# A change to a kernel

A Trainium2 kernel in raw Bass. Each change is traced through the code before it is run; then its result is given, and at the end why.

## The inputs

From the reference program:

~~~python
kernel_name = 'mk_flamingo_gated_d1_seqx_r4_b92c81'
~~~

The reference program's inputs, by name, type and shape:

~~~text
x: float32 [2, 1024, 256]
ctx_1024: float32 [2, 77, 256]
g_xattn: float32 [1]
g_ffn: float32 [1]
L0_xattn_ln_gamma: float32 [256]
L0_xattn_ln_beta: float32 [256]
L0_xattn_w_q: float32 [256, 1024]
L0_xattn_w_kv: float32 [256, 2048]
L0_xattn_w_out: float32 [1024, 256]
L0_xattn_b_out: float32 [256]
L0_xattn_gate: float32 [1]
L0_ffn_clip_x: float32 [1]
L0_ffn_clip_down: float32 [1]
L0_ffn_w_gate: float32 [704, 256]
L0_ffn_w_up: float32 [704, 256]
L0_ffn_w_down: float32 [256, 704]
~~~

## The kernel

This version passes the check below. Parts that the changes do not touch are left out, as marked.

~~~python
import concourse.bass as bass
from concourse import mybir
from contextlib import ExitStack
import numpy as np
def flamingo_gated_cross_attention_then_quantised_ffn(
    nc: bass.Bass,
    x_in: bass.AP,
    ctx_in: bass.AP,
    g_xattn: bass.AP,
    g_ffn: bass.AP,
    ln_gamma: bass.AP,
    ln_beta: bass.AP,
    w_q: bass.AP,
    w_kv: bass.AP,
    w_out: bass.AP,
    b_out: bass.AP,
    gate: bass.AP,
    clip_x: bass.AP,
    clip_down: bass.AP,
    w_gate: bass.AP,
    w_up: bass.AP,
    w_down: bass.AP,
    y_out: bass.AP,
):
    fp32, fp16, bf16 = mybir.dt.float32, mybir.dt.float16, mybir.dt.bfloat16
    ALU = mybir.AluOpType
    ACT = mybir.ActivationFunctionType
    AX = mybir.AxisListType
    P = 128
    B, S, D = x_in.shape
    KEYS = ctx_in.shape[1]
    INNER = w_q.shape[1]
    DH = 64
    H = INNER // DH
    PAIRS = H // 2
    SCALE = float(DH) ** -0.5
    FF = w_gate.shape[0]
    KD = D // P
    TILES = B * S // P
    BT = S // P
    HK = H * KEYS
    EPS = 1e-5
    QMAX = 127.0
    MAGIC = 1.5 * 2.0 ** 23
    HB = [6, 5, 5]
    H0 = [0, 6, 11]
    NB3 = 3
    JB = -(-HK // P)
    JLAST = HK - (JB - 1) * P + 1
    PTB = [4, 4, JB - 8]
    FB = FF // P
    FR = FF - FB * P
    assert FR * 2 == P and JLAST <= P
    ctx = ExitStack()
    with ctx:
        def sb(name, shape, dt):
            return ctx.enter_context(nc.sbuf_tensor(name, shape, dt))
        def sem(name):
            return ctx.enter_context(nc.semaphore(name))
        banks = [ctx.enter_context(nc.psum_tensor(f"bank{i}", [P, 512], fp32)) for i in range(8)]
# ... lines 61 to 65 left out
        M_room = sb("M", [P, 2 * KD * B * HK], fp16)
        M = M_room[:, :].rearrange("p (a i b h k) -> p a i b h k", a=2, i=KD, b=B, h=H)
        VW = sb("VW", [P, B, JB, 2, D], fp16)
        Ssb = sb("Ssb", [P, 2, JB * P], fp32)
        PT = sb("PT", [P, 2, 2, JB, P], fp16)
        wT = sb("wT", [P, FB + 2, 3 * KD, P], bf16)
        wf = sb("wf", [P, FB + 1, 2, D], fp32)
# ... lines 73 to 75 left out
        wmax = sb("wmax", [P, FB + 1, 2], fp32)
        wscale = sb("wscale", [P, FB + 1, 2], fp32)
        winv = sb("winv", [P, FB + 1, 2], fp32)
# ... lines 79 to 97 left out
        small = sb("small", [P, 5], fp32)
        sc = sb("sc", [P, 24], fp32)
        rows = sb("rows", [3 * KD, P], fp32)
        cols = sb("cols", [P, 3 * KD], fp32)
# ... lines 102 to 105 left out
        UNITS = 2 * (2 * FB + 1)
# ... lines 107 to 111 left out
        def carve(n):
            a = area[:, at[0]:at[0] + n]
            at[0] += n
            return a
        wk_sb = carve(KD * INNER).rearrange("p (i n) -> p i n", i=KD)
        wq_sb = carve(KD * INNER).rearrange("p (i n) -> p i n", i=KD)
        wqT = carve(PAIRS * D).rearrange("p (r n) -> p r n", r=PAIRS)
        wv_sb = carve(KD * INNER).rearrange("p (i n) -> p i n", i=KD)
        wo_sb = carve(PAIRS * D).rearrange("p (r n) -> p r n", r=PAIRS)
        kT = carve(PAIRS * B * KEYS).rearrange("p (r n) -> p r n", r=PAIRS)
        vT = carve(PAIRS * B * KEYS).rearrange("p (r n) -> p r n", r=PAIRS)
        ctxT = carve(KD * B * KEYS).rearrange("p (i n) -> p i n", i=KD)
        xt = carve(2 * 512).rearrange("p (a t) -> p a t", a=2)
        VWT = area[:, 0:KD * B * (HK + 1)].rearrange("p (i b n) -> p i b n", i=KD, b=B)
# ... lines 126 to 142 left out
        s_small = sem("small_loaded")
        s_rows = sem("rows_loaded")
# ... lines 145 to 150 left out
        s_wf = sem("w_gate_up_loaded")
        s_wd = sem("w_down_loaded")
        s_ident = sem("identity_made")
        s_const = sem("constants_set")
        s_job = sem("prep_job_done")
        s_read = [sem(f"bank_read{b}") for b in range(8)]
        s_Mhi = sem("M_hi_ready")
        s_vwhi = sem("vw_hi_ready")
# ... lines 159 to 168 left out
        s_wmax = sem("w_max_step")
# ... lines 170 to 182 left out
        s_lo = sem("probsT_lo3")
# ... lines 184 to 234 left out
        KJ = [(0, 3), (3, 6), (6, 8)]
        MJ = [slice(a + e, min(a + 6, H), 2) for a in range(0, H, 6) for e in range(2)]
        J_CTX = 0
        J_K = 1
        J_COL = J_K + len(KJ)
        J_WQ = J_COL + 1
        J_M = J_WQ + 4
        J_X0 = J_M + KD * len(MJ)
        J_V = J_X0 + KD
        J_X1 = J_V + len(KJ)
        J_VT = J_X1 + KD
        J_X2 = J_VT + KD * len(MJ)
        J_X3 = J_X2 + KD
        J_VW = J_X3 + KD
        JOBS = J_VW + B * JB // 2
        J_X = [J_X0, J_X1, J_X2, J_X3]
        bank_of = [n % 8 for n in range(J_V)] + [3 + n % 5 for n in range(J_V, JOBS)]
        def bank(n):
            return banks[bank_of[n]]
        def reads(n):
            return bank_of[:n + 1].count(bank_of[n])
        small_in = [g_xattn, gate, g_ffn, clip_x, clip_down]
        def permuted(n, hs):
            return bank(n)[:, 0:len(range(H)[hs]) * B * KEYS].rearrange("p (h b k) -> p b h k", b=B, k=KEYS)
        PIECES = [[(0, 1), (1, 3), (3, 5)], [(0, 3), (3, 5)], [(0, 3), (3, 5)], [(0, 3), (3, 5)]]
        def unit(n):
            half, q = divmod(n, 2 * FB + 1)
            return half, min(q // 2, FB), q % 2
        def h_dst(n):
            half, f, a = unit(n)
            if f == FB:
                return h_rest[:, 512 * half:512 * half + 512]
            return h_sb[:, f, 1024 * half + 512 * a:1024 * half + 512 * a + 512]
        def pieces():
            out = []
            for cnk in range(4):
                for a, z in PIECES[cnk]:
                    out.append((h_sb[:, a:z, 512 * cnk:512 * cnk + 512], hq[:, cnk % 2, a:z, :], 512 * (z - a)))
                if cnk % 2 == 0:
                    half = cnk // 2
                    out.append((h_rest[:, 512 * half:512 * half + 512], hq_rest[:, half, :], 512))
            return out
        PIECES_BY = [4, 6, 9, 11]
        SECOND = 6
        block = ctx.enter_context(nc.Block())
        @block.sync
        def _(sp):
            x_v = x_in.rearrange("b (t p) d -> p (b t) d", p=P)
            kv_v = w_kv.rearrange("(i p) n -> p i n", p=P)
            def load_x(g):
                sp.dma_start(x_sb[:, 4 * g:4 * g + 4, :], x_v[:, 4 * g:4 * g + 4, :]).then_inc(s_x[g], 16)
            sp.dma_start(ctx_sb, ctx_in.rearrange("b k d -> k b d")).then_inc(s_ctx, 16)
            for q, (a, z) in enumerate(((0, KJ[0][1]), (KJ[0][1], PAIRS))):
                sp.dma_start(wk_sb[:, :, P * a:P * z], kv_v[:, :, P * a:P * z]).then_inc(s_wk[q], 16)
            load_x(0)
            sp.dma_start(wq_sb, w_q.rearrange("(i p) n -> p i n", p=P)).then_inc(s_wq, 16)
            load_x(1)
            sp.dma_start(wv_sb, kv_v[:, :, INNER:2 * INNER]).then_inc(s_wv, 16)
            sp.dma_start(wo_sb, w_out.rearrange("(r p) n -> p r n", p=P)).then_inc(s_wo, 16)
            load_x(2)
            load_x(3)
            for n, w in enumerate((w_gate, w_up)):
                sp.dma_start(wf[:, 0:FB, n, :], w[0:FB * P, :].rearrange("(f p) n -> p f n", p=P)).then_inc(s_wf, 16)
                for half in range(2):
                    sp.dma_start(wf[FR * half:FR * half + FR, FB, n, :], w[FB * P:FF, :]).then_inc(s_wf, 16)
            d_v = w_down.rearrange("(i p) n -> p i n", p=P)
            sp.dma_start(wdf[:, :, 0:FF], d_v).then_inc(s_wd, 16)
            sp.dma_start(wdf[:, :, FF:FF + FR], d_v[:, :, FB * P:FF]).then_inc(s_wd, 16)
            y_v = y_out.rearrange("b (t p) d -> p (b t) d", p=P)
            for g in range(3):
                sp.wait_ge(s_y, 2 * (g + 1))
                sp.dma_start(y_v[:, 4 * g:4 * g + 4, :], y_sb[:, g % 2, :, :]).then_inc(s_store[g], 16)
            for q, s in enumerate((s_y, s_ylast)):
                sp.wait_ge(s, 7 if q == 0 else 1)
                sp.dma_start(y_v[:, 12 + 2 * q:14 + 2 * q, :], y_sb[:, 1, 2 * q:2 * q + 2, :]).then_inc(s_store[3], 16)
            for g in range(4):
                sp.wait_ge(s_store[g], 32 if g == 3 else 16)
        @block.gpsimd
        def _(pool):
# ... lines 314 to 324 left out
            def low(g):
                for i in range(KD):
                    q = KD * g + i
                    dst = xnT[:, :, i, 512 * g:512 * g + 512]
                    pool.wait_ge(s_xhi, q + 1)
                    pool.tensor_tensor(dst[:, 1, :], xt[:, q % 2, :], dst[:, 0, :], ALU.subtract).then_inc(s_xlo, 1)
            def view(a, par, c):
                return a[:, par, H0[c] * KEYS:(H0[c] + HB[c]) * KEYS].rearrange("p (h k) -> p h k", k=KEYS)
            def wide(a, par, c):
                return a[:, par, H0[c]:H0[c] + HB[c]].unsqueeze(2).to_broadcast([P, HB[c], KEYS])
            def normalise(i, par, parts=range(NB3)):
                pool.wait_ge(s_rsum, i + 1)
                for c in parts:
                    v = view(Ssb, par, c)
                    pool.tensor_tensor(v, v, wide(rs, par, c), ALU.mult).then_inc(s_norm, 1)
            def shift(i, par):
                for c in range(NB3):
                    v = view(Ssb, par, c)
                    pool.wait_ge(s_max, 3 * i + c + 1)
                    pool.tensor_tensor(v, v, wide(mx, par, c), ALU.subtract).then_inc(s_sub, 1)
            low(0)
            shift(0, 0)
            low(1)
            normalise(0, 0)
            shift(1, 1)
            low(2)
# ... lines 351 to 368 left out
            for n in range(1, UNITS, 2):
                pool.wait_ge(s_up, n // 2 + 1)
                pool.tensor_tensor(h_dst(n), silu[:, n % 3, :], up_sb[:, n // 2 % 2, :], ALU.mult).then_inc(s_hp, 1)
            for n in range(TILES // 2 - 1):
                pool.wait_ge(s_ot, n + 1)
# ... lines 374 to 376 left out
                                   x_sb[:, 2 * n:2 * n + 2, :], ALU.add).then_inc(s_y, 1)
        @block.scalar
        def _(act):
            for n, a in enumerate((ln_gamma, ln_beta, b_out)):
                act.dma_start(rows[KD * n:KD * n + KD, :], a.rearrange("(i p) -> i p", p=P)).then_inc(s_rows, 16)
            for n, a in enumerate(small_in):
                act.dma_start(small[:, n:n + 1], a.rearrange("(a n) -> a n", a=1).to_broadcast([P, 1]))\
                    .then_inc(s_small, 16)
            def read(n, out, in_, func=ACT.Copy, **kw):
                act.wait_ge(s_job, n + 1)
                return act.activation(out, in_, func, **kw)
            def done(n, ins):
                ins.then_inc(s_read[bank_of[n]], 1)
            def projected(j0, dst, scale):
                for q, (a, z) in enumerate(KJ):
                    n = j0 + q
                    done(n, read(n, dst[:, a:z, :].rearrange("p r n -> p (r n)"),
                                 bank(n)[:, 0:(z - a) * B * KEYS], scale=scale))
            def affine(g):
                for i in range(KD):
                    q = KD * g + i
                    if q >= 2:
                        act.wait_ge(s_xlo, q - 1)
                    n = J_X[g] + i
                    done(n, read(n, xt[:, q % 2, :], bank(n)[:, :], ACT.Identity, scale=cols[:, i:i + 1],
                                 bias=cols[:, KD + i:KD + i + 1]))
            def part(par, c):
                return Ssb[:, par, H0[c] * KEYS:(H0[c] + HB[c]) * KEYS]
            def hi(t, par, first=False):
                for c in range(NB3):
                    act.wait_ge(s_pt, 3 * t + c + 1)
                    if c == 0 and not first:
                        act.wait_ge(s_pv, t - 1)
                    act.activation(PT[:, par, 0, 4 * c:4 * c + PTB[c], :].rearrange("p j t -> p (j t)"),
                                   banks[3 + c][:, 0:PTB[c] * P], ACT.Copy).then_inc(s_hi, 1)
            def copies(i, par, first=False):
                for c in range(NB3):
                    act.wait_ge(s_scores, 3 * i + c + 1)
                    if c == 0 and not first:
                        act.wait_ge(s_pt, 3 * (i - 1))
                    act.activation(part(par, c), banks[c][:, 0:HB[c] * KEYS], ACT.Copy).then_inc(s_copied, 1)
            def exps(i, par, also=None):
                for c in range(NB3):
                    if also is not None and c == NB3 - 1:
                        act.wait_ge(s_wt, also + 1)
                    act.wait_ge(s_sub, 3 * i + c + 1)
                    act.activation(part(par, c), part(par, c), ACT.Exp).then_inc(s_exp, 1)
            done(J_CTX, read(J_CTX, ctxT.rearrange("p i n -> p (i n)"), bank(J_CTX)[:, 0:KD * B * KEYS]))
            projected(J_K, kT, SCALE)
            done(J_COL, read(J_COL, cols[:, :], bank(J_COL)[:, 0:3 * KD]))
            def roots(g):
                act.wait_ge(s_ve1, g + 1)
                act.activation(root[:, 0, 4 * g:4 * g + 4], var_e[:, 0, 4 * g:4 * g + 4], ACT.Sqrt).then_inc(s_root1, 1)
            roots(0)
            for q in range(4):
                n = J_WQ + q
                done(n, read(n, wqT[:, 2 * q:2 * q + 2, :].rearrange("p r n -> p (r n)"), bank(n)[:, :]))
            roots(1)
            for i in range(KD):
                for q, hs in enumerate(MJ):
                    n = J_M + i * len(MJ) + q
                    read(n, M[:, 0, i, :, hs, :], permuted(n, hs)).then_inc(s_Mhi, 1)
            affine(0)
            projected(J_V, vT, 1.0)
            copies(0, 0, True)
            affine(1)
            roots(2)
            roots(3)
            act.wait_ge(s_small, 16 * len(small_in))
            act.activation(sc[:, 0:3], small[:, 0:3], ACT.Tanh).then_inc(s_gate, 1)
            act.activation(sc[:, 3:5], small[:, 3:5], ACT.Exp, scale=-1.0).then_inc(s_gate, 1)
            exps(0, 0)
            copies(1, 1, True)
            for b in range(B):
                act.activation(VWT[:, :, b, HK], cols[:, 2 * KD:3 * KD], ACT.Copy).then_inc(s_bcol, 1)
            for i in range(KD):
                for q, hs in enumerate(MJ):
                    n = J_VT + i * len(MJ) + q
                    dst = VWT[:, i, :, 0:HK].rearrange("p b (h k) -> p b h k", k=KEYS)[:, :, hs, :]
                    done(n, read(n, dst, permuted(n, hs)))
            exps(1, 1)
            affine(2)
            affine(3)
            for q in range(B * JB // 2):
                n = J_VW + q
                b, j = divmod(2 * q, JB)
                src = bank(n)[:, :].rearrange("p (j n) -> p j n", j=2)
                if j + 2 < JB:
                    read(n, VW[:, b, j:j + 2, 0, :], src).then_inc(s_vwhi, 1)
                else:
                    read(n, VW[:, b, j, 0, :], src[:, 0, :])
                    act.activation(VW[0:JLAST, b, j + 1, 0, :], src[0:JLAST, 1, :], ACT.Copy).then_inc(s_vwhi, 1)
            hi(0, 0, True)
            copies(2, 0)
            exps(2, 0)
            hi(1, 1, True)
            copies(3, 1)
            exps(3, 1)
            act.wait_ge(s_wready, 1)
# ... lines 476 to 509 left out
            def spread(g):
                act.wait_ge(s_xqp, g + 1)
                act.activation(xqT[:, :, 512 * g:512 * g + 512],
                               banks[6 + g % 2][:, :].bitcast(bf16).rearrange("p (i t) -> p i t", i=KD),
                               ACT.Copy).then_inc(s_xqT, 1)
# ... lines 515 to 545 left out
        def _(dve):
            steps = {}
            def link(ins, s):
                steps[s.name] = steps.get(s.name, 0) + 1
                ins.then_inc(s, 1)
                dve.wait_ge(s, steps[s.name])
            def newton(n, a, z, done):
                r, w, v = rstd[:, n, a:z], nwt[:, n, a:z], var_e[:, n, a:z]
                link(dve.reciprocal(r, root[:, n, a:z]), s_newton)
                link(dve.tensor_tensor(w, r, r, ALU.mult), s_newton)
                link(dve.tensor_tensor(w, w, v, ALU.mult), s_newton)
                link(dve.tensor_scalar(w, w, -0.5, 1.5, ALU.mult, ALU.add), s_newton)
                dve.tensor_tensor(r, r, w, ALU.mult).then_inc(done, 1)
            def statistics(g):
                dve.wait_ge(s_x[g], 16)
                for t in range(4 * g, 4 * g + 4):
                    ins = dve.bn_stats(st1[:, t, :], x_sb[:, t, :])
                link(ins, s_st1)
                for t in range(4 * g, 4 * g + 4):
                    ins = dve.bn_aggr(mv1[:, t, :], st1[:, t, :])
                link(ins, s_mv1)
                dve.tensor_scalar(var_e[:, 0, 4 * g:4 * g + 4], mv1[:, 4 * g:4 * g + 4, 1], 1.0 + EPS, EPS * EPS,
                                  ALU.mult, ALU.add).then_inc(s_ve1, 1)
            def normalised(g):
                dve.wait_ge(s_root1, g + 1)
                newton(0, 4 * g, 4 * g + 4, s_rstd1)
                dve.wait_ge(s_rstd1, g + 1)
                if g >= 2:
                    dve.wait_ge(s_job, J_X[g - 2] + KD)
                for q in range(4):
                    t = 4 * g + q
                    ins = dve.tensor_scalar(xn[:, g % 2, q, :], x_sb[:, t, :], mv1[:, t, 0:1], rstd[:, 0, t:t + 1],
                                            ALU.subtract, ALU.mult)
                ins.then_inc(s_xn, 1)
            def high(g):
                for i in range(KD):
                    q = KD * g + i
                    n = J_X[g] + i
                    dve.wait_ge(s_read[bank_of[n]], reads(n))
                    dve.tensor_copy(xnT[:, 0, i, 512 * g:512 * g + 512], xt[:, q % 2, :]).then_inc(s_xhi, 1)
            statistics(0)
            normalised(0)
            statistics(1)
            normalised(1)
            for i in range(KD):
                for q, hs in enumerate(MJ):
                    n = J_M + i * len(MJ) + q
                    dve.wait_ge(s_Mhi, i * len(MJ) + q + 1)
                    dve.tensor_tensor(M[:, 1, i, :, hs, :], permuted(n, hs), M[:, 0, i, :, hs, :], ALU.subtract)\
                        .then_inc(s_read[bank_of[n]], 1)
            def lo(t, par, c):
                dve.wait_ge(s_hi, 3 * t + c + 1)
                flat = PT[:, par, :, 4 * c:4 * c + PTB[c], :].rearrange("p a j t -> p a (j t)")
                dve.tensor_tensor(flat[:, 1, :], banks[3 + c][:, 0:PTB[c] * P], flat[:, 0, :], ALU.subtract)\
                    .then_inc(s_lo, 1)
            def heads(par, c):
                return Ssb[:, par, H0[c] * KEYS:(H0[c] + HB[c]) * KEYS].rearrange("p (h k) -> p h k", k=KEYS)
            def maxima(i, par, c):
                dve.wait_ge(s_copied, 3 * i + c + 1)
                dve.tensor_reduce(mx[:, par, H0[c]:H0[c] + HB[c]], heads(par, c), AX.X, ALU.max).then_inc(s_max, 1)
            def sums(i, par):
                for c in range(NB3):
                    dve.wait_ge(s_exp, 3 * i + c + 1)
                    ins = dve.tensor_reduce(sm[:, par, H0[c]:H0[c] + HB[c]], heads(par, c), AX.X, ALU.add)
                ins.then_inc(s_sum, 1)
                dve.wait_ge(s_sum, i + 1)
                dve.reciprocal(rs[:, par, :], sm[:, par, :]).then_inc(s_rsum, 1)
            def largest(t):
                xcs = xc[:, bass.ds(t, 1), :].rearrange("p a n -> p (a n)")
                dve.tensor_reduce(amax[:, bass.ds(t, 1)], xcs, AX.X, ALU.max, apply_absolute_value=True)\
                    .then_inc(s_am, 1)
            def step(i, par, soft=True, low=True, res=True, big=True, bk=6):
                t, tp = i - 3, 1 - par
                if big:
                    dve.wait_ge(s_xc, t)
                if low:
                    for c in range(NB3):
                        lo(i - 2, par, c)
                if res:
                    xs = x_sb[:, bass.ds(t, 1), :].rearrange("p a n -> p (a n)")
                    xcs = xc[:, bass.ds(t, 1), :].rearrange("p a n -> p (a n)")
                    mvt = mv2[:, bass.ds(t, 1), :].rearrange("p a n -> p (a n)")
                    dve.wait_ge(s_pv, t + 1)
                    dve.scalar_tensor_tensor(out=xs, in0=banks[bk][:, 0:D], scalar=sc[:, 5:6], in1=xs,
                                             op0=ALU.mult, op1=ALU.add).then_inc(s_x2, 1)
                if soft:
                    maxima(i, par, 0)
                if res:
                    dve.wait_ge(s_x2, t + 1)
                if soft:
                    maxima(i, par, 1)
                if res:
                    dve.bn_stats(st2[:, tp, :], xs).then_inc(s_bn, 1)
                    dve.wait_ge(s_bn, t + 1)
                if soft:
                    maxima(i, par, 2)
                if res:
                    dve.bn_aggr(mvp[:, tp, :], st2[:, tp, :]).then_inc(s_mv, 1)
                if big:
                    largest(i - 4)
                if res:
                    dve.wait_ge(s_mv, t + 1)
                    dve.tensor_scalar(xcs, xs, mvp[:, tp, 0:1], None, ALU.subtract).then_inc(s_xc, 1)
                    dve.tensor_copy(mvt, mvp[:, tp, :]).then_inc(s_mvc, 1)
                if soft:
                    sums(i, par)
            high(0)
            statistics(2)
            statistics(3)
            normalised(2)
            for c in range(NB3):
                maxima(0, 0, c)
            high(1)
            normalised(3)
            sums(0, 0)
            for c in range(NB3):
                maxima(1, 1, c)
            dve.wait_ge(s_wf, 16 * 6)
            link(dve.tensor_reduce(wmax[:, :, :], wf[:, :, :, :], AX.X, ALU.max, apply_absolute_value=True), s_wmax)
            link(dve.tensor_scalar(wscale[:, :, :], wmax[:, :, :], 1.0 / QMAX, None, ALU.mult), s_wmax)
            link(dve.reciprocal(winv[:, :, :], wscale[:, :, :]), s_wmax)
            high(2)
            sums(1, 1)
            high(3)
            dve.wait_ge(s_gate, 2)
            dve.tensor_tensor(sc[:, 5:6], sc[:, 0:1], sc[:, 1:2], ALU.mult).then_inc(s_tgate, 1)
            dve.tensor_scalar(sc[:, 6:8], sc[:, 3:5], 1.0, None, ALU.add).then_inc(s_tgate, 1)
            dve.wait_ge(s_tgate, 2)
            dve.reciprocal(sc[:, 8:10], sc[:, 6:8]).then_inc(s_tgate, 1)
            for q in range(B * JB // 2):
                n = J_VW + q
                b, j = divmod(2 * q, JB)
                src = bank(n)[:, :].rearrange("p (j n) -> p j n", j=2)
                dve.wait_ge(s_vwhi, q + 1)
                if j + 2 < JB:
                    ins = dve.tensor_tensor(VW[:, b, j:j + 2, 1, :], src, VW[:, b, j:j + 2, 0, :], ALU.subtract)
                else:
                    dve.tensor_tensor(VW[:, b, j, 1, :], src[:, 0, :], VW[:, b, j, 0, :], ALU.subtract)
                    ins = dve.tensor_tensor(VW[0:JLAST, b, j + 1, 1, :], src[0:JLAST, 1, :],
                                            VW[0:JLAST, b, j + 1, 0, :], ALU.subtract)
                ins.then_inc(s_read[bank_of[n]], 1)
            dve.wait_ge(s_wd, 16 * 2)
            link(dve.tensor_reduce(dmax[:, :], wdf[:, :, :], AX.X, ALU.max, apply_absolute_value=True), s_wmax)
            link(dve.tensor_scalar(dscale[:, :], dmax[:, :], 1.0 / QMAX, None, ALU.mult), s_wmax)
            dve.reciprocal(dinv[:, :], dscale[:, :]).then_inc(s_wready, 1)
            dve.wait_ge(s_tgate, 3)
            step(2, 0, res=False, big=False)
            step(3, 1, big=False)
            with dve.Fori(2, TILES // 2) as pair:
                i = dve.snap(pair * 2)
# ... lines 696 to 698 left out
            rs_last = rs[:, 1, H0[2]:H].unsqueeze(2).to_broadcast([P, HB[2], KEYS])
            dve.tensor_tensor(heads(1, 2), heads(1, 2), rs_last, ALU.mult).then_inc(s_norm, 1)
            step(TILES, 0, soft=False)
            step(TILES + 1, 1, soft=False)
            step(TILES + 2, 0, soft=False, low=False, bk=0)
            dve.wait_ge(s_mvc, TILES)
            dve.tensor_scalar(var_e[:, 1, :], mv2[:, :, 1], EPS, None, ALU.add).then_inc(s_ve2, 1)
            dve.wait_ge(s_xc, TILES)
            largest(TILES - 1)
# ... lines 708 to 724 left out
            def integers(g):
                dve.wait_ge(s_xr[g], 1)
                if g >= 2:
                    dve.wait_ge(s_xqp, g - 1)
                dve.tensor_scalar(xq[:, g % 2, :, :], xc[:, 4 * g:4 * g + 4, :], MAGIC + QMAX, MAGIC, ALU.min,
                                  ALU.subtract).then_inc(s_xcl, 1)
                dve.wait_ge(s_xcl, g + 1)
                dve.tensor_scalar(xq[:, g % 2, :, :], xq[:, g % 2, :, :], -QMAX - 1.0, None, ALU.max).then_inc(s_xq, 1)
# ... lines 733 to 735 left out
            def h_max(n):
                if n % 2:
                    dve.wait_ge(s_hp, n // 2 + 1)
                else:
                    dve.wait_ge(s_h, n // 2 + 1)
                dve.tensor_reduce(hm[:, n:n + 1], h_dst(n), AX.X, ALU.max, apply_absolute_value=True).then_inc(s_hm, 1)
# ... lines 742 to 768 left out
            def scaled(n):
                dve.wait_ge(s_dn, n + 1)
                if n >= 2:
                    dve.wait_ge(s_y, n - 1)
                dve.tensor_tensor(otmp[:, n % 2, :, :],
                                  banks[n % 6][:, :].rearrange("p (t n) -> p t n", t=2),
                                  out_row[:, :].unsqueeze(1).to_broadcast([P, 2, D]), ALU.mult).then_inc(s_ot, 1)
# ... lines 776 to 798 left out
        def _(pe):
            def claim(n):
                if reads(n) > 1:
                    pe.wait_ge(s_read[bank_of[n]], reads(n) - 1)
            def was_read(n):
                pe.wait_ge(s_read[bank_of[n]], reads(n))
# ... lines 805 to 811 left out
            ins.then_inc(s_job, 1)
            def project(j0, w):
                for q, (a, z) in enumerate(KJ):
                    n = j0 + q
                    if w is wk_sb and q < 2:
                        pe.wait_ge(s_wk[q], 16)
                    claim(n)
                    for r in range(a, z):
                        for i in range(KD):
                            ins = pe.matmul(bank(n)[:, (r - a) * B * KEYS:(r - a + 1) * B * KEYS],
                                            w[:, i, P * r:P * r + P], ctxT[:, i, :], start=i == 0, stop=i == KD - 1)
                    ins.then_inc(s_job, 1)
            def per_head(j0, left, right):
                for i in range(KD):
                    for q in range(0, len(MJ), 2):
                        n = j0 + i * len(MJ) + q
                        claim(n)
                        claim(n + 1)
                        for k in range(len(range(H)[MJ[q]])):
                            for e in range(2):
                                h = range(H)[MJ[q + e]][k]
                                o = DH * e
                                ins = pe.matmul(bank(n + e)[:, k * B * KEYS:(k + 1) * B * KEYS],
                                                left[o:o + DH, h // 2, P * i:P * i + P], right[o:o + DH, h // 2, :],
                                                start=True, stop=True)
                        ins.then_inc(s_job, 2)
            def transposed_x(g):
                pe.wait_ge(s_xn, g + 1)
                for i in range(KD):
                    n = J_X[g] + i
                    if reads(n) > 1:
                        claim(n)
                    for q in range(4):
                        ins = pe.transpose(bank(n)[:, P * q:P * q + P], xn[:, g % 2, q, P * i:P * i + P], ident[:, :])
                    ins.then_inc(s_job, 1)
            def scores(i, bt, first=False):
                for c in range(NB3):
                    if not first:
                        pe.wait_ge(s_copied, 3 * (i - 1) + c + 1)
                    k = 0
                    for kd in range(KD):
                        for a, m in ((0, 0), (1, 0), (0, 1)):
                            rhs = M[:, m, kd, bass.ds(bt, 1), H0[c]:H0[c] + HB[c], :].rearrange("p b h k -> p (b h k)")
                            ins = pe.matmul(banks[c][:, 0:HB[c] * KEYS], xnT[:, a, kd, bass.ds(i * P, P)], rhs,
                                            start=k == 0, stop=k == 3 * KD - 1)
                            k += 1
                    ins.then_inc(s_scores, 1)
            def transposes(t, par, first=False):
                pe.wait_ge(s_norm, 3 * t + 3)
                for c in range(NB3):
                    if not first:
                        pe.wait_ge(s_lo, 3 * (t - 1) + c + 1)
                    for j in range(PTB[c]):
                        blk = 4 * c + j
                        ins = pe.transpose(banks[3 + c][:, P * j:P * j + P], Ssb[:, par, P * blk:P * blk + P],
                                           ident[:, :])
                    ins.then_inc(s_pt, 1)
            def attend(t, bt, par, first=False, bk=6):
                pe.wait_ge(s_lo, 3 * t + 3)
                if not first:
                    pe.wait_ge(s_x2, t)
                k = 0
                for j in range(JB):
                    n = P if j < JB - 1 else JLAST
                    for a, m in ((0, 0), (0, 1), (1, 0)):
                        rhs = VW[0:n, bass.ds(bt, 1), j, m, :].rearrange("p b n -> p (b n)")
                        ins = pe.matmul(banks[bk][:, 0:D], PT[0:n, par, a, j, :], rhs, start=k == 0,
                                        stop=k == 3 * JB - 1)
                        k += 1
                ins.then_inc(s_pv, 1)
            was_read(J_CTX)
            project(J_K, wk_sb)
            pe.wait_ge(s_rows, 16 * 3)
            pe.transpose(bank(J_COL)[:, 0:3 * KD], rows[:, :], ident[0:3 * KD, 0:3 * KD]).then_inc(s_job, 1)
            pe.wait_ge(s_wq, 16)
            for q in range(4):
# ... lines 888 to 891 left out
                        ins = pe.transpose(bank(n)[:, D * r + P * i:D * r + P * i + P],
                                           wq_sb[:, i, P * (2 * q + r):P * (2 * q + r) + P], ident[:, :])
                ins.then_inc(s_job, 1)
            for n in range(J_K, J_M):
                was_read(n)
            per_head(J_M, wqT, kT)
            transposed_x(0)
            for n in range(J_M, J_X0):
                was_read(n)
            pe.wait_ge(s_xlo, KD)
            scores(0, 0, True)
            pe.wait_ge(s_wv, 16)
            project(J_V, wv_sb)
            transposed_x(1)
            scores(1, 0)
            pe.wait_ge(s_wo, 16)
            for n in range(J_V, J_X1):
                was_read(n)
            per_head(J_VT, wo_sb, vT)
            transposed_x(2)
            transposed_x(3)
            for n in range(J_VT, J_X2):
                was_read(n)
            pe.wait_ge(s_bcol, B)
            for q in range(B * JB // 2):
                n = J_VW + q
                claim(n)
                for k in range(2):
                    b, j = divmod(2 * q + k, JB)
                    w = P if j < JB - 1 else JLAST
                    for i in range(KD):
                        ins = pe.transpose(bank(n)[0:w, D * k + P * i:D * k + P * i + P],
                                           VWT[:, i, b, P * j:P * j + w], ident[:, :])
                ins.then_inc(s_job, 1)
            pe.wait_ge(s_const, 5)
            for n in range(JOBS - 5, JOBS):
                was_read(n)
            transposes(0, 0, True)
            scores(2, 0)
            attend(0, 0, 0, True)
            transposes(1, 1)
            scores(3, 0)
# ... lines 934 to 965 left out
            def transposed_integers(g):
                pe.wait_ge(s_xq, g + 1)
                if g >= 2:
                    pe.wait_ge(s_xqT, g - 1)
                dst = banks[6 + g % 2][:, :].bitcast(bf16).rearrange("p (i t) -> p i t", i=KD)
                for q in range(4):
                    for i in range(KD):
                        ins = pe.transpose(dst[:, i, P * q:P * q + P], xq[:, g % 2, q, P * i:P * i + P],
                                           ident16[:, :])
                ins.then_inc(s_xqp, 1)
# ... lines 976 to 1023 left out
_INS = ['x', 'ctx_1024', 'g_xattn', 'g_ffn', 'L0_xattn_ln_gamma', 'L0_xattn_ln_beta', 'L0_xattn_w_q',
        'L0_xattn_w_kv', 'L0_xattn_w_out', 'L0_xattn_b_out', 'L0_xattn_gate', 'L0_ffn_clip_x',
        'L0_ffn_clip_down', 'L0_ffn_w_gate', 'L0_ffn_w_up', 'L0_ffn_w_down']
_OUTS = [((2, 1024, 256), 'float32')]
def kernel(**inputs):
# ... lines 1029 to 1034 left out
    for name in _INS:
        a = _np.ascontiguousarray(inputs[name])
        arrays[f"in_{name}_dram"] = a
        args.append(nc.dram_tensor(f"in_{name}_dram", a.shape, _mybir.dt.from_np(a.dtype), kind="ExternalInput").ap())
    for i, (shape, dtype) in enumerate(_OUTS):
        dt = _mybir.dt.from_np(_np.dtype(dtype))
        args.append(nc.dram_tensor(f"out_{i}_dram", shape, dt, kind="ExternalOutput").ap())
# ... lines 1042 to 1046 left out
~~~

## The check

Each version is built for the chip and then run in the instruction-level simulator with its race detector on. The run must end, and the outputs must be finite and agree with the reference within bounds. A version can fail by a data race, a semaphore race, a deadlock, NaN or inf, wrong values, a read of memory that it has not written, or a refusal by the build. The simulator fills memory that was never written with NaN and refuses most reads of bytes that still belong to an earlier tile. The race detector takes semaphore waits and drains, with what follows from them, as order. Queue order serves between TensorE's matmuls and transposes, except in the row-tile case below; on another engine it does not order a compute instruction's write after an earlier compute instruction's read, whatever the distance. It also counts as data races, when nothing orders them, two engines on one PSUM bank and 32-partition quadrant, reads included; two matmuls from different row tiles of one tiling mode into one bank and quadrant; and two Pool instructions in which different Q7 cores both read or both write the same 16 partitions, the cores being counted from each operand's start partition. A wait on an engine's compute instruction covers its earlier compute instructions. Most reads of SBUF or PSUM bytes last written under another tensor's name are refused, padding included.

## Change 1, to the kernel above

~~~diff
--- before.py
+++ after.py
@@ -236,23 +236,25 @@
         MJ = [slice(a + e, min(a + 6, H), 2) for a in range(0, H, 6) for e in range(2)]
         J_CTX = 0
         J_K = 1
-        J_COL = J_K + len(KJ)
+        J_X0 = J_K + len(KJ)
+        J_COL = J_X0 + KD
         J_WQ = J_COL + 1
         J_M = J_WQ + 4
-        J_X0 = J_M + KD * len(MJ)
-        J_V = J_X0 + KD
-        J_X1 = J_V + len(KJ)
-        J_VT = J_X1 + KD
+        J_X1 = J_M + KD * len(MJ)
+        J_V = J_X1 + KD
+        J_VT = J_V + len(KJ)
         J_X2 = J_VT + KD * len(MJ)
         J_X3 = J_X2 + KD
         J_VW = J_X3 + KD
         JOBS = J_VW + B * JB // 2
         J_X = [J_X0, J_X1, J_X2, J_X3]
-        bank_of = [n % 8 for n in range(J_V)] + [3 + n % 5 for n in range(J_V, JOBS)]
+        bank_of = [n % 8 for n in range(J_X1)] + [3 + n % 5 for n in range(J_X1, J_VW)]\
+            + [3 + (3 + n) % 5 for n in range(JOBS - J_VW)]
         def bank(n):
             return banks[bank_of[n]]
         def reads(n):
             return bank_of[:n + 1].count(bank_of[n])
+        PER_HEAD = [(q + e, i) for q in range(0, len(MJ), 2) for i in range(KD) for e in range(2)]
         small_in = [g_xattn, gate, g_ffn, clip_x, clip_down]
         def permuted(n, hs):
             return bank(n)[:, 0:len(range(H)[hs]) * B * KEYS].rearrange("p (h b k) -> p b h k", b=B, k=KEYS)
@@ -288,9 +290,14 @@
                 sp.dma_start(wk_sb[:, :, P * a:P * z], kv_v[:, :, P * a:P * z]).then_inc(s_wk[q], 16)
             load_x(0)
             sp.dma_start(wq_sb, w_q.rearrange("(i p) n -> p i n", p=P)).then_inc(s_wq, 16)
+            for n, a in enumerate((ln_gamma, ln_beta, b_out)):
+                sp.dma_start(rows[KD * n:KD * n + KD, :], a.rearrange("(i p) -> i p", p=P)).then_inc(s_rows, 16)
             load_x(1)
             sp.dma_start(wv_sb, kv_v[:, :, INNER:2 * INNER]).then_inc(s_wv, 16)
             sp.dma_start(wo_sb, w_out.rearrange("(r p) n -> p r n", p=P)).then_inc(s_wo, 16)
+            for n, a in enumerate(small_in):
+                sp.dma_start(small[:, n:n + 1], a.rearrange("(a n) -> a n", a=1).to_broadcast([P, 1]))\
+                    .then_inc(s_small, 16)
             load_x(2)
             load_x(3)
             for n, w in enumerate((w_gate, w_up)):
@@ -343,8 +350,8 @@
                     pool.wait_ge(s_max, 3 * i + c + 1)
                     pool.tensor_tensor(v, v, wide(mx, par, c), ALU.subtract).then_inc(s_sub, 1)
             low(0)
+            low(1)
             shift(0, 0)
-            low(1)
             normalise(0, 0)
             shift(1, 1)
             low(2)
@@ -377,18 +384,15 @@
                                    x_sb[:, 2 * n:2 * n + 2, :], ALU.add).then_inc(s_y, 1)
         @block.scalar
         def _(act):
-            for n, a in enumerate((ln_gamma, ln_beta, b_out)):
-                act.dma_start(rows[KD * n:KD * n + KD, :], a.rearrange("(i p) -> i p", p=P)).then_inc(s_rows, 16)
-            for n, a in enumerate(small_in):
-                act.dma_start(small[:, n:n + 1], a.rearrange("(a n) -> a n", a=1).to_broadcast([P, 1]))\
-                    .then_inc(s_small, 16)
+            act.preload_act_table(ACT.Sqrt)
             def read(n, out, in_, func=ACT.Copy, **kw):
                 act.wait_ge(s_job, n + 1)
                 return act.activation(out, in_, func, **kw)
             def done(n, ins):
                 ins.then_inc(s_read[bank_of[n]], 1)
-            def projected(j0, dst, scale):
-                for q, (a, z) in enumerate(KJ):
+            def projected(j0, dst, scale, qs):
+                for q in qs:
+                    a, z = KJ[q]
                     n = j0 + q
                     done(n, read(n, dst[:, a:z, :].rearrange("p r n -> p (r n)"),
                                  bank(n)[:, 0:(z - a) * B * KEYS], scale=scale))
@@ -421,54 +425,62 @@
                         act.wait_ge(s_wt, also + 1)
                     act.wait_ge(s_sub, 3 * i + c + 1)
                     act.activation(part(par, c), part(par, c), ACT.Exp).then_inc(s_exp, 1)
-            done(J_CTX, read(J_CTX, ctxT.rearrange("p i n -> p (i n)"), bank(J_CTX)[:, 0:KD * B * KEYS]))
-            projected(J_K, kT, SCALE)
-            done(J_COL, read(J_COL, cols[:, :], bank(J_COL)[:, 0:3 * KD]))
             def roots(g):
                 act.wait_ge(s_ve1, g + 1)
                 act.activation(root[:, 0, 4 * g:4 * g + 4], var_e[:, 0, 4 * g:4 * g + 4], ACT.Sqrt).then_inc(s_root1, 1)
+            def folded(qs):
+                for q in qs:
+                    n = J_VW + q
+                    b, j = divmod(2 * q, JB)
+                    src = bank(n)[:, :].rearrange("p (j n) -> p j n", j=2)
+                    if j + 2 < JB:
+                        read(n, VW[:, b, j:j + 2, 0, :], src).then_inc(s_vwhi, 1)
+                    else:
+                        read(n, VW[:, b, j, 0, :], src[:, 0, :])
+                        act.activation(VW[0:JLAST, b, j + 1, 0, :], src[0:JLAST, 1, :], ACT.Copy).then_inc(s_vwhi, 1)
+            done(J_CTX, read(J_CTX, ctxT.rearrange("p i n -> p (i n)"), bank(J_CTX)[:, 0:KD * B * KEYS]))
+            projected(J_K, kT, SCALE, range(2))
             roots(0)
+            projected(J_K, kT, SCALE, [2])
             for q in range(4):
                 n = J_WQ + q
+                if q == 0:
+                    done(J_COL, read(J_COL, cols[:, :], bank(J_COL)[:, 0:3 * KD]))
                 done(n, read(n, wqT[:, 2 * q:2 * q + 2, :].rearrange("p r n -> p (r n)"), bank(n)[:, :]))
-            roots(1)
-            for i in range(KD):
-                for q, hs in enumerate(MJ):
-                    n = J_M + i * len(MJ) + q
-                    read(n, M[:, 0, i, :, hs, :], permuted(n, hs)).then_inc(s_Mhi, 1)
-            affine(0)
-            projected(J_V, vT, 1.0)
-            copies(0, 0, True)
+            for k, (q, i) in enumerate(PER_HEAD):
+                if k == 0:
+                    act.wait_ge(s_read[bank_of[J_COL]], reads(J_COL))
+                    affine(0)
+                if k == 6:
+                    roots(1)
+                n = J_M + k
+                read(n, M[:, 0, i, :, MJ[q], :], permuted(n, MJ[q])).then_inc(s_Mhi, 1)
             affine(1)
             roots(2)
             roots(3)
+            copies(0, 0, True)
             act.wait_ge(s_small, 16 * len(small_in))
             act.activation(sc[:, 0:3], small[:, 0:3], ACT.Tanh).then_inc(s_gate, 1)
             act.activation(sc[:, 3:5], small[:, 3:5], ACT.Exp, scale=-1.0).then_inc(s_gate, 1)
+            projected(J_V, vT, 1.0, [0])
             exps(0, 0)
-            copies(1, 1, True)
+            projected(J_V, vT, 1.0, range(1, 3))
             for b in range(B):
                 act.activation(VWT[:, :, b, HK], cols[:, 2 * KD:3 * KD], ACT.Copy).then_inc(s_bcol, 1)
-            for i in range(KD):
-                for q, hs in enumerate(MJ):
-                    n = J_VT + i * len(MJ) + q
-                    dst = VWT[:, i, :, 0:HK].rearrange("p b (h k) -> p b h k", k=KEYS)[:, :, hs, :]
-                    done(n, read(n, dst, permuted(n, hs)))
-            exps(1, 1)
+            copies(1, 1, True)
+            for k, (q, i) in enumerate(PER_HEAD):
+                if k == 6:
+                    exps(1, 1)
+                n = J_VT + k
+                dst = VWT[:, i, :, 0:HK].rearrange("p b (h k) -> p b h k", k=KEYS)[:, :, MJ[q], :]
+                done(n, read(n, dst, permuted(n, MJ[q])))
             affine(2)
             affine(3)
-            for q in range(B * JB // 2):
-                n = J_VW + q
-                b, j = divmod(2 * q, JB)
-                src = bank(n)[:, :].rearrange("p (j n) -> p j n", j=2)
-                if j + 2 < JB:
-                    read(n, VW[:, b, j:j + 2, 0, :], src).then_inc(s_vwhi, 1)
-                else:
-                    read(n, VW[:, b, j, 0, :], src[:, 0, :])
-                    act.activation(VW[0:JLAST, b, j + 1, 0, :], src[0:JLAST, 1, :], ACT.Copy).then_inc(s_vwhi, 1)
             hi(0, 0, True)
+            folded(range(0, 5))
             copies(2, 0)
             exps(2, 0)
+            folded(range(5, B * JB // 2))
             hi(1, 1, True)
             copies(3, 1)
             exps(3, 1)
@@ -583,16 +595,6 @@
                     n = J_X[g] + i
                     dve.wait_ge(s_read[bank_of[n]], reads(n))
                     dve.tensor_copy(xnT[:, 0, i, 512 * g:512 * g + 512], xt[:, q % 2, :]).then_inc(s_xhi, 1)
-            statistics(0)
-            normalised(0)
-            statistics(1)
-            normalised(1)
-            for i in range(KD):
-                for q, hs in enumerate(MJ):
-                    n = J_M + i * len(MJ) + q
-                    dve.wait_ge(s_Mhi, i * len(MJ) + q + 1)
-                    dve.tensor_tensor(M[:, 1, i, :, hs, :], permuted(n, hs), M[:, 0, i, :, hs, :], ALU.subtract)\
-                        .then_inc(s_read[bank_of[n]], 1)
             def lo(t, par, c):
                 dve.wait_ge(s_hi, 3 * t + c + 1)
                 flat = PT[:, par, :, 4 * c:4 * c + PTB[c], :].rearrange("p a j t -> p a (j t)")
@@ -649,47 +651,65 @@
                     dve.tensor_copy(mvt, mvp[:, tp, :]).then_inc(s_mvc, 1)
                 if soft:
                     sums(i, par)
-            high(0)
+            def folded(qs):
+                for q in qs:
+                    n = J_VW + q
+                    b, j = divmod(2 * q, JB)
+                    src = bank(n)[:, :].rearrange("p (j n) -> p j n", j=2)
+                    dve.wait_ge(s_vwhi, q + 1)
+                    if j + 2 < JB:
+                        ins = dve.tensor_tensor(VW[:, b, j:j + 2, 1, :], src, VW[:, b, j:j + 2, 0, :], ALU.subtract)
+                    else:
+                        dve.tensor_tensor(VW[:, b, j, 1, :], src[:, 0, :], VW[:, b, j, 0, :], ALU.subtract)
+                        ins = dve.tensor_tensor(VW[0:JLAST, b, j + 1, 1, :], src[0:JLAST, 1, :],
+                                                VW[0:JLAST, b, j + 1, 0, :], ALU.subtract)
+                    ins.then_inc(s_read[bank_of[n]], 1)
+            statistics(0)
+            normalised(0)
+            statistics(1)
+            for k, (q, i) in enumerate(PER_HEAD):
+                if k == 0:
+                    high(0)
+                if k == 6:
+                    normalised(1)
+                n, hs = J_M + k, MJ[q]
+                dve.wait_ge(s_Mhi, k + 1)
+                dve.tensor_tensor(M[:, 1, i, :, hs, :], permuted(n, hs), M[:, 0, i, :, hs, :], ALU.subtract)\
+                    .then_inc(s_read[bank_of[n]], 1)
+            high(1)
             statistics(2)
             statistics(3)
-            normalised(2)
             for c in range(NB3):
                 maxima(0, 0, c)
-            high(1)
+            normalised(2)
+            sums(0, 0)
             normalised(3)
-            sums(0, 0)
             for c in range(NB3):
                 maxima(1, 1, c)
-            dve.wait_ge(s_wf, 16 * 6)
-            link(dve.tensor_reduce(wmax[:, :, :], wf[:, :, :, :], AX.X, ALU.max, apply_absolute_value=True), s_wmax)
-            link(dve.tensor_scalar(wscale[:, :, :], wmax[:, :, :], 1.0 / QMAX, None, ALU.mult), s_wmax)
-            link(dve.reciprocal(winv[:, :, :], wscale[:, :, :]), s_wmax)
-            high(2)
-            sums(1, 1)
-            high(3)
             dve.wait_ge(s_gate, 2)
             dve.tensor_tensor(sc[:, 5:6], sc[:, 0:1], sc[:, 1:2], ALU.mult).then_inc(s_tgate, 1)
             dve.tensor_scalar(sc[:, 6:8], sc[:, 3:5], 1.0, None, ALU.add).then_inc(s_tgate, 1)
             dve.wait_ge(s_tgate, 2)
             dve.reciprocal(sc[:, 8:10], sc[:, 6:8]).then_inc(s_tgate, 1)
-            for q in range(B * JB // 2):
-                n = J_VW + q
-                b, j = divmod(2 * q, JB)
-                src = bank(n)[:, :].rearrange("p (j n) -> p j n", j=2)
-                dve.wait_ge(s_vwhi, q + 1)
-                if j + 2 < JB:
-                    ins = dve.tensor_tensor(VW[:, b, j:j + 2, 1, :], src, VW[:, b, j:j + 2, 0, :], ALU.subtract)
-                else:
-                    dve.tensor_tensor(VW[:, b, j, 1, :], src[:, 0, :], VW[:, b, j, 0, :], ALU.subtract)
-                    ins = dve.tensor_tensor(VW[0:JLAST, b, j + 1, 1, :], src[0:JLAST, 1, :],
-                                            VW[0:JLAST, b, j + 1, 0, :], ALU.subtract)
-                ins.then_inc(s_read[bank_of[n]], 1)
+            dve.wait_ge(s_wf, 16 * 6)
+            link(dve.tensor_reduce(wmax[:, :, :], wf[:, :, :, :], AX.X, ALU.max, apply_absolute_value=True), s_wmax)
+            link(dve.tensor_scalar(wscale[:, :, :], wmax[:, :, :], 1.0 / QMAX, None, ALU.mult), s_wmax)
+            link(dve.reciprocal(winv[:, :, :], wscale[:, :, :]), s_wmax)
+            sums(1, 1)
+            high(2)
+            high(3)
+            for c in range(NB3):
+                lo(0, 0, c)
+            folded(range(0, 5))
+            for c in range(NB3):
+                maxima(2, 0, c)
+            folded(range(5, B * JB // 2))
+            sums(2, 0)
             dve.wait_ge(s_wd, 16 * 2)
             link(dve.tensor_reduce(dmax[:, :], wdf[:, :, :], AX.X, ALU.max, apply_absolute_value=True), s_wmax)
             link(dve.tensor_scalar(dscale[:, :], dmax[:, :], 1.0 / QMAX, None, ALU.mult), s_wmax)
             dve.reciprocal(dinv[:, :], dscale[:, :]).then_inc(s_wready, 1)
             dve.wait_ge(s_tgate, 3)
-            step(2, 0, res=False, big=False)
             step(3, 1, big=False)
             with dve.Fori(2, TILES // 2) as pair:
                 i = dve.snap(pair * 2)
@@ -821,10 +841,12 @@
                             ins = pe.matmul(bank(n)[:, (r - a) * B * KEYS:(r - a + 1) * B * KEYS],
                                             w[:, i, P * r:P * r + P], ctxT[:, i, :], start=i == 0, stop=i == KD - 1)
                     ins.then_inc(s_job, 1)
-            def per_head(j0, left, right):
-                for i in range(KD):
-                    for q in range(0, len(MJ), 2):
-                        n = j0 + i * len(MJ) + q
+            def per_head(j0, left, right, made):
+                for q in range(0, len(MJ), 2):
+                    for n in made[q // 2]:
+                        was_read(n)
+                    for i in range(KD):
+                        n = j0 + KD * q + 2 * i
                         claim(n)
                         claim(n + 1)
                         for k in range(len(range(H)[MJ[q]])):
@@ -881,6 +903,7 @@
                 ins.then_inc(s_pv, 1)
             was_read(J_CTX)
             project(J_K, wk_sb)
+            transposed_x(0)
             pe.wait_ge(s_rows, 16 * 3)
             pe.transpose(bank(J_COL)[:, 0:3 * KD], rows[:, :], ident[0:3 * KD, 0:3 * KD]).then_inc(s_job, 1)
             pe.wait_ge(s_wq, 16)
@@ -892,30 +915,33 @@
                         ins = pe.transpose(bank(n)[:, D * r + P * i:D * r + P * i + P],
                                            wq_sb[:, i, P * (2 * q + r):P * (2 * q + r) + P], ident[:, :])
                 ins.then_inc(s_job, 1)
-            for n in range(J_K, J_M):
-                was_read(n)
-            per_head(J_M, wqT, kT)
-            transposed_x(0)
-            for n in range(J_M, J_X0):
+            per_head(J_M, wqT, kT, [[J_K, J_WQ, J_WQ + 1], [J_K + 1, J_WQ + 2], [J_K + 2, J_WQ + 3]])
+            transposed_x(1)
+            for n in range(J_M, J_X1):
                 was_read(n)
             pe.wait_ge(s_xlo, KD)
             scores(0, 0, True)
             pe.wait_ge(s_wv, 16)
             project(J_V, wv_sb)
-            transposed_x(1)
             scores(1, 0)
             pe.wait_ge(s_wo, 16)
-            for n in range(J_V, J_X1):
-                was_read(n)
-            per_head(J_VT, wo_sb, vT)
+            per_head(J_VT, wo_sb, vT, [[J_V], [J_V + 1], [J_V + 2]])
             transposed_x(2)
             transposed_x(3)
+            for c in range(NB3):
+                was_read(max(n for n in range(J_VW) if bank_of[n] == 3 + c))
+            pe.wait_ge(s_const, 5)
+            transposes(0, 0, True)
             for n in range(J_VT, J_X2):
                 was_read(n)
             pe.wait_ge(s_bcol, B)
             for q in range(B * JB // 2):
+                if q == 5:
+                    scores(2, 0)
                 n = J_VW + q
                 claim(n)
+                if 2 <= q < 5:
+                    pe.wait_ge(s_lo, q - 1)
                 for k in range(2):
                     b, j = divmod(2 * q + k, JB)
                     w = P if j < JB - 1 else JLAST
@@ -923,11 +949,8 @@
                         ins = pe.transpose(bank(n)[0:w, D * k + P * i:D * k + P * i + P],
                                            VWT[:, i, b, P * j:P * j + w], ident[:, :])
                 ins.then_inc(s_job, 1)
-            pe.wait_ge(s_const, 5)
             for n in range(JOBS - 5, JOBS):
                 was_read(n)
-            transposes(0, 0, True)
-            scores(2, 0)
             attend(0, 0, 0, True)
             transposes(1, 1)
             scores(3, 0)
~~~

### Trace

Step 1. The hunks in order.
- Numbering: J_X0 moves before J_COL and J_X1 before J_V. `bank_of` gets three ranges and `PER_HEAD` is added.
- SP: the `rows` and `small` DMAs move here from ACT.
- Pool: low(1) goes before shift(0, 0).
- ACT: `preload_act_table`, split `projected`, `folded` defined, and K, affine, roots, copies, exps and hi reordered.
- DVE: `folded` defined, the prologue reordered, and `step(2, 0, ...)` unrolled into lo, maxima and sums around `folded`.
- PE: `per_head` reordered with partial `was_read` lists; transposed_x(0), transposed_x(1), transposes(0) and scores(2) move; an `s_lo` wait is added in the VW loop.

Step 2. Numbers. H = 16, PAIRS = 8, KD = 2, MJ has 6 slices. The halves "range(0, 5)" and the pairing by JB fit JB = 10, so PTB = [4, 4, 2]. Jobs: CTX 0, K 1-3, X0 4-5, COL 6, WQ 7-10, M 11-22, X1 23-24, V 25-27, VT 28-39, X2 40-41, X3 42-43, VW 44-53. Banks: n % 8 through 22. From 23: 6,7,3,4,5 repeating, so 40-43 are 3,4,5,6. The VW ten are 6,7,3,4,5,6,7,3,4,5.

Does PE issue in that order, as `s_job` counting needs? K, X0, COL, WQ, M, X1, V, VT, X2, X3, VW: yes. scores and transposes use `s_scores` and `s_pt` instead.

Step 3. Does `n = j0 + KD * q + 2 * i` match `PER_HEAD`? q=0: offsets 0,1 (i=0), 2,3 (i=1). q=2: 4..7. q=4: 8..11. `PER_HEAD` lists (0,0),(1,0),(0,1),(1,1),(2,0)...: the same.

Step 4. Are the `made` lists enough? q=0 takes heads 0-5, pairs 0-2: kT from job J_K, wqT pairs 0-1 and 2-3 from J_WQ and J_WQ+1. q=2 takes pairs 3-5: J_K+1, with pair 3 already waited and 4-5 from J_WQ+2. q=4 takes pairs 6-7: J_K+2 and J_WQ+3. For vT, KJ gives one job per block. All covered. The two row tiles of a pair write banks n and n+1, always different (15,16 are banks 7,0; 32,33 are 5,6), and reuse goes through `claim`.

Step 5. Bank reuse early. Job 6 writes bank 6 unclaimed, its first use. Jobs 8-10 reuse banks 0-2; the WQ loop's lines 888-891 are left out (partly left out: kernel). Before the change job 8 already reused a bank, and the four missing lines must set n and open two loops. Job 11 bank 3 claims job 3; job 12 bank 4 claims job 4, which affine(0) reads before ACT's M loop. Job 23 bank 6: readers 6, 14, 22, so the claim waits 3, the last by DVE. `high(1)` waits 4 and 3 for banks 6 and 7, which are those counts. Increments from ACT and DVE on one `s_read` are chained by PE's claim, so none can stand in for another.

Step 6. Start-up: can a cycle form? transposed_x(0) needs `s_xn` 1, which needs roots(0). ACT issues roots(0) after K0 and K1, which PE finished before transposed_x(0). K2 is in bank 3 with no wait on ACT. ACT then reads K2, COL, WQ, and waits `s_read[bank_of[J_COL]]` at 1, so `cols` has landed before affine(0) uses it as scale and bias. DVE's high(0) needs affine(0), before ACT's first M read. At k=6 ACT does roots(1), needing `s_ve1` 2, and DVE ran statistics(1) before its loop; DVE's normalised(1) at k=6 needs only that root. The ACT reads k=0..5 need jobs 11-16, claiming jobs 3-8, all read. No cycle.

Step 7. Next stretch. affine(1) needs jobs 23 and 24, after DVE's last M subtraction. high(1) follows, then statistics(2) and (3), which feed roots(2) and (3), then copies(0). scores(0) waited for all M jobs, whose DVE increments follow the hi writes. DVE maxima(0) then wait `s_copied`. Pool runs low(0), low(1) (needing high(1), already issued), then shift(0, 0). ACT's V[0] needs PE project V, after scores(0). exps(0) needs shift(0, 0). normalised(2) waits `s_job` 6, exactly jobs 4 and 5 done; normalised(3) waits 25, X1 done. Neither stalls on later work.

Step 8. VWT overlays wk_sb, wq_sb and the start of wqT in `area`. Is the earlier bias-column write still after PE's reads? `projected(J_V, vT, 1.0, range(1, 3))` waits `s_job` 28, past all M jobs, and a wait on PE covers its earlier instructions. Both names are views of `area`. The VT copies wait for still later jobs.

Step 9. exps(1, 1) in the middle of VT, k=6. It needs shift(1, 1), after normalise(0, 0), after DVE sums(0). DVE's maxima(1) needs copies(1), which ACT issues before VT. DVE then waits on `s_gate` (set before) and DMA, then sums(1, 1). affine(3) waits `s_xlo` 5, from Pool low(2) after high(2), which DVE issues once sums(1, 1) are done. It closes.

Step 10. transposes(0) into banks 3-5 before VW. The `max(...)` jobs are 40, 41, 42; `was_read` on each orders PE after ACT's affine reads. Job 43 sits in bank 6, untouched. `s_const` and `s_norm` 3 precede it. Then q=2,3,4 write banks 3,4,5 with `s_lo` >= 1,2,3; DVE's lo waited `s_hi`, so ACT's read is covered too. q=0,1 use banks 6 and 7 under `claim`: job 44's bank 6 has eight earlier readers, the last being affine(3). q=7..9 claim jobs 46-48, read by DVE after lo.

Step 11. The loop of three engines there. ACT: hi(0), folded 0-4, copies(2), exps(2), folded 5-9. DVE: lo(0), folded 0-4, maxima(2), folded 5-9, sums(2). PE: transposes(0), q 0-4, scores(2), q 5-9. scores(2) needs copies(1), done. copies(2) needs `s_pt` 3, done, so Ssb parity 0 is free. exps(2) needs Pool's shift(2, 0), after DVE maxima(2), which precedes DVE's folded 5. Pool's lines 351-368 are left out; `s_wready` now rises after sums(2, 0). ACT's printed wait on it stands after exps(3, 1), and step(3, 1) follows the increment on DVE, so the printed part does not cycle.

Step 12. Buffer reuse in the unrolled step. The `rs` and `sm` parity 0 rewrites in sums(2) follow lo(0), which follows `s_hi`, `s_pt` and `s_norm`, hence Pool's normalise(0) and the earlier reciprocal. `mx` parity 0 was read by shift(0, 0), ahead of exps(0) and DVE's sums(0) wait. lo, maxima, sums are all that step(2) held with res and big off. sc[:, 5] is first read in a step with res, after `s_tgate` 3.

Step 13. attend(0) follows `was_read` of 49-53 (banks 6,7,3,4,5); DVE's last increments cover its earlier VW subtractions. transposes(1) then finds banks 3-5 read, and `s_lo` holds again.

Step 14. The moved DMAs are plain copies on SP, with the same 48 and 80 thresholds; the Trainium skill puts both SP and ACT on hardware descriptor generation. `preload_act_table` is a name the rest does not show; the Trainium skill does not describe the call, though it says cheap functions such as copy sit in every table set, so loading Sqrt early cannot spoil the Copy reads.

Step 15. Weighing. No printed line leaves an access unordered. The riskiest new access is the VW write into banks 3-5 after transposes(0), closed by `pe.wait_ge(s_lo, q - 1)`. Remaining doubts are the unseen Pool section and the new call. The forecast is a pass.

Verdict before the run: it passes the check (chance of passing: 84 in 100).

### Result

The version passed the check.

## Why change 1 passed

A near version failed with a data race:

~~~text
RaceCondition: Single-core race (core 0)
READ(cols) without proper synchronization with prior op WRITE(cols) which is Activation instruction #6, but this READ is only synchronized with Activation instructions through #4.
Prior Instruction I-254 : ACT Activation wait:S[prep_job_done]>=7 out=[dt.float32@cols_set:[[6, 128], [1, 6]]] in=[dt.float32@bank6_set:[[512, 128], [1, 6]], 0, 1, 0] func=ActivationFunctionType.Copy  update:S[bank_read6]++1
[cut]
~~~

From that version to this one:

~~~diff
--- before.py
+++ after.py
@@ -450,4 +450,5 @@
             for k, (q, i) in enumerate(PER_HEAD):
                 if k == 0:
+                    act.wait_ge(s_read[bank_of[J_COL]], reads(J_COL))
                     affine(0)
                 if k == 6:
~~~

The place that could most easily have broken is affine(0). Its Identity activation takes `scale=cols[:, i:i + 1]` and a `cols` bias, which ACT itself wrote a few instructions earlier with the J_COL copy. In the old order `for n in range(J_K, J_M): was_read(n)` on PE came before per_head and transposed_x(0), so affine's `s_job` wait also covered that copy. The change removes that loop and transposes x before the `rows` transpose. Job 4 then proves nothing about job 6.

`act.wait_ge(s_read[bank_of[J_COL]], reads(J_COL))` restores the order: J_COL is job 6, bank 6, first use, so the wait is for 1.

The near version lacks only this line. Its message names the copy, which waits `prep_job_done` at 7 and updates `bank_read6`, as Activation #6: CTX, K0, K1, roots(0), K2, COL. The cover through #4 is roots(0), reached through `s_root1`, DVE and `s_xn`. The cut message does not print the reader; affine(0) is likely.

The rule comes from the message and the check: an ACT read of ACT's own write needs a wait or an explicit drain, and queue order does not serve. The Trainium skill measures a ScalarE accumulator output read stale as the next operand; for VectorE one intervening op removed such staleness. Four wqT copies stand between here, so the near version's effect on a chip is unclear, not run.

The trace in hindsight. The forecast was right. Step 6 decided it: the wait on `s_read[bank_of[J_COL]]` at 1 makes `cols` land before affine(0) uses it, which is exactly what the near version lacks. Step 15 named a different place, the VW write after transposes(0), as riskiest; that one also holds by the `s_lo` waits. Recounted: job 6 in bank 6, job 23's claim of 3, eight earlier uses of bank 6 before job 44, and thresholds 48 and 80 all agree. Steps 5 and 11 rested partly on left-out lines, and step 14 on the new call; the pass settles all three for the simulator.

To carry over. When jobs are renumbered so that a consumer's matmul work moves ahead of the job that fills its scale and bias, check which wait still covers the same-engine write of those operands, since the old cover may have come from a removed loop on another engine.
